# A change to a kernel

A Trainium2 kernel in raw Bass. Each change is traced through the code before it is run; then its result is given, and at the end why.

## The inputs

From the reference program:

~~~python
kernel_name = 'mk_audio_tower_d1_tok_audfeat512_r4_466a31'
~~~

The reference program's inputs, by name, type and shape:

~~~text
x: float32 [8, 750, 128]
L0_tok_W1: float32 [128, 512]
L0_tok_b1: float32 [512]
L0_tok_W2: float32 [512, 512]
L0_tok_b2: float32 [512]
L0_tok_W3: float32 [512, 1]
L0_tok_b3: float32 [1]
L0_attn_norm_w: float32 [1, 1, 128]
L0_attn_w_qkv: float32 [128, 1536]
L0_attn_mem_kv: float32 [2, 8, 64, 8]
L0_attn_w_out: float32 [512, 128]
L0_attn_b_out: float32 [128]
L0_attn_out_norm_w: float32 [1, 1, 128]
L0_ffn_switch_w: float32 [16, 128]
L0_ffn_switch_b: float32 [16]
L0_ffn_expert_w: float32 [16, 128, 128]
L0_ffn_expert_b: float32 [16, 128]
~~~

## The kernel

This version passes the check below. Parts that the changes do not touch are left out, as marked.

~~~python
from contextlib import ExitStack
import numpy as np
import concourse.bass as bass
from concourse import mybir
F32 = mybir.dt.float32
F32R = mybir.dt.float32r
BF16 = mybir.dt.bfloat16
U32 = mybir.dt.uint32
I32 = mybir.dt.int32
ALU = mybir.AluOpType
ACT = mybir.ActivationFunctionType
AX = mybir.AxisListType
class Counted:
    def __init__(self, sem, per):
        self.sem, self.per = sem, per
    def count(self, b, k):
        return b * self.per + k
def after(eng, counted, b, k):
    eng.wait_ge(counted.sem, counted.count(b, k))
def audio_tower(nc, x, W1, b1, W2, b2, W3, b3, norm_w, w_qkv, mem_kv, w_out, b_out, out_norm_w,
                switch_w, switch_b, expert_w, expert_b, out):
    B, T, C = x.shape
    H = W1.shape[1]
    G = T // 2
    TP = 125
    TJ, GJ = T // TP, G // TP
    HK = H // 128
    HALF = T // 2
    HP = HALF + 1
    HEADS, D = mem_kv.shape[1], mem_kv.shape[2]
    NM = mem_kv.shape[3]
    HID = HEADS * D
    PAIRS = HID // 128
    NK = G + NM
    KEYS = [slice(a, min(a + 128, NK)) for a in range(0, NK, 128)]
    TOKS = [slice(a, min(a + 128, G)) for a in range(0, G, 128)]
    KJ = len(KEYS)
    MEM = G - TOKS[-1].start
    E = switch_w.shape[0]
    CAP = int(1.2 * B * G / E)
    N = (B - 1) * G
    TS = 120
    ROOM = 2 * TS
    SLOTS = E * ROOM
    EPS = 1e-5
    ROOT_C = float(C) ** 0.5
    LAST = B - 1
    GATHERED_FIRST = 3
    with ExitStack() as ctx:
        def sb(name, shape, dt=F32):
            return ctx.enter_context(nc.sbuf_tensor(name, shape, dt))
        def counted(name, per):
            return Counted(ctx.enter_context(nc.semaphore(name)), per)
        def sem(name):
            return ctx.enter_context(nc.semaphore(name))
        slot_x = nc.dram_tensor("slot_x", [SLOTS + N, C], F32, kind="Internal").ap()
        slot_y = nc.dram_tensor("slot_y", [SLOTS, C], F32, kind="Internal").ap()
        psA = [ctx.enter_context(nc.psum_tensor(f"psA{i}", [128, 512], F32)) for i in range(2)]
        psB = [ctx.enter_context(nc.psum_tensor(f"psB{i}", [128, 512], F32)) for i in range(2)]
        psC = [ctx.enter_context(nc.psum_tensor(f"psC{i}", [128, 512], F32)) for i in range(4)]
        ident = sb("ident", [128, 128])
# ... lines 62 to 79 left out
        Wqh = sb("Wqh", [C, 3 * HID], F32R); Wql = sb("Wql", [C, 3 * HID], F32R)
        mkv = sb("mkv", [128, 2, PAIRS, NM])
# ... lines 82 to 104 left out
        A = sb("A", [TP, TJ, G])
# ... lines 106 to 110 left out
        xn = sb("xn", [TP, GJ, C])
        xh = sb("xh", [C, G + 1], F32R); xl = sb("xl", [C, G + 1], F32R)
        v = sb("v", [128, KJ, HID])
        qm = sb("qm", [TP, GJ, HEADS])
        qa = sb("qa", [128, GJ, HID])
        q = qa[0:TP]
        Wqf = qa[:].rearrange("p j d -> p (j d)")
        qsum = sb("qsum", [TP, GJ * HEADS])
        rq = sb("rq", [TP, GJ * HEADS])
        nkm = sb("nkm", [128, PAIRS])
        ek = sb("ek", [128, PAIRS, NK])
        ksum = sb("ksum", [128, PAIRS])
        rk = sb("rk", [128, PAIRS])
        kT = sb("kT", [128, KJ, HID])
        qT = sb("qT", [128, GJ, PAIRS, TP])
        cbd = sb("cbd", [128, PAIRS, 128])
        m = sb("m", [128, PAIRS, C])
        o = sb("o", [TP, GJ, C])
        osq = sb("osq", [TP, GJ, C])
        ss = sb("ss", [TP, GJ])
# ... lines 131 to 167 left out
        only = [t[:, i * G:(i + 1) * G] for t in wide for i in range(t.shape[1] // G)][0:E]
        IN_QT = qT.shape[1] * qT.shape[2] * qT.shape[3] // G
# ... lines 170 to 176 left out
        s_prep = sem("s_prep")
# ... lines 178 to 185 left out
        c_l2 = counted("c_l2", 6); c_b2 = counted("c_b2", 6); c_g2 = counted("c_g2", 6); c_z = counted("c_z", 6)
        c_nz = counted("c_nz", 1); c_sig = counted("c_sig", 1); c_s = counted("c_s", 2); c_scan = counted("c_scan", 1); c_cs = counted("c_cs", 1)
        c_rt = counted("c_rt", 1); c_csn = counted("c_csn", 1)
        c_rel = counted("c_rel", 1); c_clip = counted("c_clip", 1); c_warp = counted("c_warp", 1)
        c_h = counted("c_h", 1); c_hres = counted("c_hres", 1); c_bn = counted("c_bn", 3); c_mv = counted("c_mv", 1)
        c_var = counted("c_var", 2); c_rs1 = counted("c_rs1", 1); c_sc = counted("c_sc", 4)
        c_xn = counted("c_xn", 1); c_xnt = counted("c_xnt", 1); c_xh = counted("c_xh", 1); c_xl = counted("c_xl", 1)
        c_v = counted("c_v", 3); c_vc = counted("c_vc", 3)
        c_q = counted("c_q", 3); c_qm = counted("c_qm", 3); c_qs = counted("c_qs", 3)
        c_k = counted("c_k", 4); c_km = counted("c_km", 4); c_ke = counted("c_ke", 4)
        c_qe = counted("c_qe", 3); c_qsum = counted("c_qsum", 1); c_rq = counted("c_rq", 1); c_qn = counted("c_qn", 1)
        c_kt = counted("c_kt", 3); c_kta = counted("c_kta", 3)
        c_qt = counted("c_qt", 3); c_qtc = counted("c_qtc", 3)
        c_ctx = counted("c_ctx", 1); c_cba = counted("c_cba", 1); c_cbd = counted("c_cbd", 1)
        c_m = counted("c_m", 1); c_rk = counted("c_rk", 1); c_ms = counted("c_ms", 1)
        c_fin = counted("c_fin", 1); c_o = counted("c_o", 1); c_ss = counted("c_ss", 3); c_rs2 = counted("c_rs2", 1); c_ro = counted("c_ro", 2)
        c_on = counted("c_on", 3); c_h2 = counted("c_h2", 1)
        c_bn2 = counted("c_bn2", 3); c_mv2 = counted("c_mv2", 1); c_var2 = counted("c_var2", 1); c_rs3 = counted("c_rs3", 1); c_xf = counted("c_xf", 1)
        c_xft = counted("c_xft", 1); c_xfc = counted("c_xfc", 1); c_lg = counted("c_lg", 1); c_lb = counted("c_lb", 1)
# ... lines 205 to 214 left out
        ROW_ORDER = list(range(GATHERED_FIRST)) + [LAST] + list(range(GATHERED_FIRST, LAST))
        block = ctx.enter_context(nc.Block())
        def bank_xf(b):
            return psC[2] if row_is(b, LAST) else psA[1]
        def bank_lg(b):
            return psC[3] if row_is(b, LAST) else psA[0]
        def bank_pos(b):
            return psB[1] if row_is(b, LAST - 1) else psC[1]
        def row_is(b, row):
            return isinstance(b, int) and b == row
        def ends(b):
            return row_is(b, LAST - 1) or row_is(b, LAST)
        def bank_warp(b):
            return psA[0] if row_is(b, LAST) else psC[2]
        def bank_xn(b):
            return psB[1] if row_is(b, LAST) else psC[1]
        def bank_vq(b, j):
            return psB[0] if row_is(b, LAST) and j == 2 else psC[(2 + j) % 4]
        def h2_slot(j):
            return j % 4
        def h2_before(j):
            return j + 4 if j < 2 else j
        def half_cols(j):
            c = (j % GJ) * TP
            return j // GJ, slice(c, c + TP)
        def before(b):
            return None if isinstance(b, int) and b == 0 else b - 1
        def has_next(m):
            return not isinstance(m, int) or m < LAST
        def pipeline(eng, step, ending, setup):
            def rows(i):
                return [b if 0 <= b < B else None for b in (i + 1, i, i - 1, i - 2)]
# ... lines 247 to 258 left out
            def load_tokens(b, prev):
                if prev is not None:
                    after(sp, c_xt, prev, 2)
                    after(sp, c_dx, prev, 1)
                sp.dma_start(xt[:], x[bass.ds(b, 1)].rearrange("o (j p) c -> p (o j) c", p=TP)).then_inc(c_x.sem, 16)
            def load_next_tokens(b, prev):
                if prev is not None:
                    after(sp, c_dx, prev, 1)
                sp.dma_start(xs[:, 0:TJ - 1, :],
                             x[bass.ds(b, 1), 1:1 + (TJ - 1) * TP].rearrange("o (j p) c -> p (o j) c", p=TP)).then_inc(c_xs.sem, 16)
                sp.dma_start(xs[0:TP - 1, TJ - 1, :],
                             x[bass.ds(b, 1), 1 + (TJ - 1) * TP:T].rearrange("o p c -> p (o c)")).then_inc(c_xs.sem, 16)
# ... lines 271 to 316 left out
        def _(pool):
# ... lines 318 to 350 left out
            def differences(b, prev):
                after(pool, c_x, b, 16)
                after(pool, c_xs, b, 32)
                if prev is not None:
                    after(pool, c_warp, prev, 1)
                pool.tensor_tensor(dx[:], xt[:], xs[:], ALU.subtract).then_inc(c_dx.sem, 1)
            def sigmoid_pow(b, prev):
                after(pool, c_nz, b, 1)
                if prev is not None:
                    after(pool, c_s, prev, 1)
                pool.tensor_tensor(sg[:, 1], euler[:], sg[:, 0], ALU.pow).then_inc(c_sig.sem, 1)
            def norm1(b, prev):
                after(pool, c_var, b, 2)
                if prev is not None:
                    after(pool, c_sc, prev, 4)
                pool.tensor_tensor(rs1[:, 2:4], rs1[:, 0:2], half[:], ALU.pow).then_inc(c_rs1.sem, 1)
            def norm2(b, prev):
                after(pool, c_ss, b, 3)
                if prev is not None:
                    after(pool, c_ro, prev, 1)
                pool.tensor_tensor(rs2[:, 0], ss[:], p_half, ALU.pow).then_inc(c_rs2.sem, 1)
            def norm3(b, prev):
                after(pool, c_var2, b, 1)
                if prev is not None:
                    after(pool, c_xf, prev, 1)
                pool.tensor_tensor(rs3[:, 1], rs3[:, 0], m_half, ALU.pow).then_inc(c_rs3.sem, 1)
            def counts(b, prev):
                if prev is not None:
                    after(pool, c_cnt, prev, 4)
                    after(pool, c_pos, prev, 1)
                pool.tensor_copy(cnt[:, 0, :], cnt[:, GJ, :]).then_inc(c_cnt.sem, 1)
                after(pool, c_oh, b, 1)
                for j in range(GJ):
                    after(pool, c_cnt, b, j + 1)
                    pool.tensor_tensor(cnt[:, j + 1, :], cnt[:, j, :], oh[:, j, :], ALU.add).then_inc(c_cnt.sem, 1)
            def scatter(b, prev):
# ... lines 387 to 408 left out
                for j in range(GJ):
                    pool.indirect_dma_start(out=slot_x, out_offset=bass.IndirectOffsetOnAxis(ap=idx_s[:, j:j + 1], axis=0),
                                            in_=xf[:, j, :], in_offset=None,
                                            bounds_check=SLOTS + N - 1, oob_is_err=True).then_inc(c_sct.sem, 16)
            def step(m, f, k, r):
                if f is not None:
# ... lines 415 to 426 left out
            def ending(f, k, r):
                if f is not None:
                    sigmoid_pow(f, before(f))
                if r is not None and r < LAST:
                    scatter(r, before(r))
                if f is not None:
                    norm1(f, before(f))
                if k is not None:
                    norm2(k, before(k))
                    norm3(k, before(k))
                    counts(k, before(k))
# ... lines 438 to 442 left out
            for b in range(LAST):
                for j in range(GJ):
                    pool.indirect_dma_start(out=yg[b][:, j, :], out_offset=None, in_=slot_y,
                                            in_offset=bass.IndirectOffsetOnAxis(ap=idx_g[:, b * GJ + j:b * GJ + j + 1], axis=0),
                                            bounds_check=SLOTS - 1, oob_is_err=True).then_inc(s_yg[b], 16)
        @block.scalar
        def _(act):
            def copy(out_, in_):
                return nc.scalar.activation(out_, in_, ACT.Copy)
            def x_hi(b, prev, i):
                after(act, c_xt, b, i + 1)
                if prev is not None:
                    after(act, c_l1, prev, 8)
                copy(xTh[:, i, 0:HALF], psA[i][:, 0:HALF]).then_inc(c_xth.sem, 1)
            def gelu1(b, prev, i, k):
                n = i * HK + k
                after(act, c_l1, b, n + 1)
                if prev is not None and k == 0:
                    after(act, c_h1l, prev, i + 1)
                nc.scalar.activation(h1[:, k, i, :], psA[n % 2][:, 0:HP], ACT.Gelu, bias=b1c[:, k:k + 1]).then_inc(c_g1.sem, 1)
            def gelu2(b, j):
                after(act, c_b2, b, j + 1)
                slot = h2b[:, h2_slot(j), :]
                nc.scalar.activation(slot, slot, ACT.Gelu).then_inc(c_g2.sem, 1)
            def take_h(b, prev):
                after(act, c_warp, b, 1)
                if prev is not None:
                    after(act, c_xn, prev, 1)
                    after(act, c_hres, prev, 1)
                copy(h[:].rearrange("p j c -> p (j c)"), bank_warp(b)[0:TP, 0:GJ * C]).then_inc(c_h.sem, 1)
            def xn_hi(b, prev):
                after(act, c_xnt, b, 1)
                if prev is not None:
                    after(act, c_k, prev, 4)
                copy(xh[:, 0:G], bank_xn(b)[:, 0:G]).then_inc(c_xh.sem, 1)
            def take_v(b, prev, j):
                after(act, c_v, b, j + 1)
                if prev is not None:
                    after(act, c_ctx, prev, 1)
                n = TOKS[j].stop - TOKS[j].start
                copy(v[0:n, j, :], bank_vq(b, j)[0:n, :]).then_inc(c_vc.sem, 1)
            def query_exp(b, j):
                after(act, c_qs, b, j + 1)
                nc.scalar.activation(q[:, j, :], q[:, j, :], ACT.Exp).then_inc(c_qe.sem, 1)
            def key_exp(b, prev, p):
                after(act, c_km, b, p + 1)
                if prev is not None and p == 0:
                    after(act, c_kt, prev, KJ)
                    after(act, c_rk, prev, 1)
                nc.scalar.activation(ek[:, p, :], psC[(1 + p) % 4][:, 0:NK], ACT.Exp, bias=nkm[:, p:p + 1],
                                     accum_out=ksum[:, p:p + 1]).then_inc(c_ke.sem, 1)
            def route_exp(b, prev):
                after(act, c_ls, b, 1)
                nc.scalar.activation(le[:].rearrange("p j e -> p (j e)"), le[:].rearrange("p j e -> p (j e)"),
                                     ACT.Exp).then_inc(c_le.sem, 1)
            def take_kt(b, prev, j):
                after(act, c_kt, b, j + 1)
                if prev is not None:
                    after(act, c_ctx, prev, 1)
                n = KEYS[j].stop - KEYS[j].start
                copy(kT[0:n, j, :], psC[j][0:n, :]).then_inc(c_kta.sem, 1)
            def take_qt(b, prev, j):
                after(act, c_qt, b, j + 1)
                if prev is not None:
                    after(act, c_fin, prev, 1)
                copy(qT[:, j, :, :].rearrange("p a t -> p (a t)"), psC[j][:, 0:PAIRS * TP]).then_inc(c_qtc.sem, 1)
            def take_ctx(b, prev):
                after(act, c_ctx, b, 1)
                if prev is not None:
                    after(act, c_m, prev, 1)
                copy(cbd[D:128, :, D:128], psC[0][D:128, :].rearrange("p (a d) -> p a d", a=PAIRS)[:, :, D:128]).then_inc(c_cba.sem, 1)
                if ends(b):
                    copy(cbd[0:D, :, 0:D], psC[0][0:D, :].rearrange("p (a d) -> p a d", a=PAIRS)[:, :, 0:D]).then_inc(c_cbd.sem, 1)
            def take_xft(b, prev):
                after(act, c_xft, b, 1)
                if prev is not None:
                    after(act, c_lg, prev, 1)
                copy(xfT[:], bank_xf(b)[:, 0:G]).then_inc(c_xfc.sem, 1)
            def setup():
                act.wait_ge(s_prept, 1)
                copy(mvT[:], psC[0][0:NM, 0:HID]).then_inc(s_prepc, 1)
                act.wait_ge(s_prept, 2)
                copy(swT[:], psC[1][:, 0:E]).then_inc(s_prepc, 1)
                for i in range(4):
                    act.wait_ge(s_prept, 3 + i)
                    copy(ewT[:, 4 * i:4 * i + 4, :], psC[2 + i % 2][:].rearrange("p (e f) -> p e f", e=4)).then_inc(s_prepc, 1)
                act.wait_ge(s_prepc, 1)
                act.dma_start(v[MEM:MEM + NM, KJ - 1, :], mvT[:]).then_inc(s_mem, 16)
            def x_hi_next(m):
                if has_next(m):
                    for i in range(2):
                        x_hi(m + 1, m, i)
            def take_tokens(p):
                act.wait_ge(s_ext, p + 1)
                if p == 0:
                    after(act, c_kt, LAST, KJ)
                if p >= 2:
                    act.wait_ge(s_ey, p - 1)
                copy(sxT[:, p % 2, :], psA[p % 2][:, 0:2 * ROOM]).then_inc(s_exc, 1)
            def step(m, f, k, r):
                if m is not None:
                    gelu1(m, before(m), 0, 0)
                    gelu1(m, before(m), 0, 1)
                if f is not None:
                    gelu2(f, 5)
                if k is not None:
# ... lines 549 to 584 left out
                if f is not None:
                    query_exp(f, 1)
                    query_exp(f, 2)
                    for p in range(3):
                        key_exp(f, before(f), p)
                if m is not None:
                    x_hi_next(m)
                if f is not None:
                    key_exp(f, before(f), 3)
                if k is not None:
                    route_exp(k, before(k))
                if m is not None:
                    gelu2(m, 4)
            def ending(f, k, r):
                if f is not None:
                    gelu2(f, 5)
                if k is not None:
                    for j in range(KJ):
                        take_kt(k, before(k), j)
# ... lines 604 to 620 left out
                    for p in range(4, E // 2):
                        take_tokens(p)
                if k is not None:
                    take_xft(k, before(k))
                if f is not None:
                    for j in range(GJ):
                        query_exp(f, j)
                    for p in range(PAIRS):
                        key_exp(f, before(f), p)
                if k is not None:
                    route_exp(k, before(k))
            for i in range(2):
                x_hi(0, None, i)
            act.wait_ge(s_b1, 16)
            pipeline(act, step, ending, setup)
        @block.tensor
        def _(pe):
            mm = nc.tensor.matmul
            def split(ps, wh, wl, mh, ml):
                mm(ps, wh, ml, start=True, stop=False)
                mm(ps, wl, mh, start=False, stop=False)
                return mm(ps, wh, mh, start=False, stop=True)
            def x_transposed(b, prev, i, k):
                after(pe, c_x, b, 16)
                if prev is not None:
                    after(pe, c_g1, prev, 7 + i)
                if k is not None:
                    after(pe, c_lb if i == 0 else c_xfc, k, 1)
                for j in range(GJ):
                    last = nc.tensor.transpose(psA[i][:, j * TP:(j + 1) * TP], xt[:, GJ * i + j, :], ident[0:TP, 0:TP])
                last.then_inc(c_xt.sem, 1)
            def layer1(b, prev, i, k):
                n = i * HK + k
                after(pe, c_xtl, b, i + 1)
                if n < 2:
                    after(pe, c_xtl, b, n + 1)
                else:
                    after(pe, c_g1, b, n - 1)
                w = slice(k * 128, (k + 1) * 128)
                split(psA[n % 2][:, 0:HP], W1h[:, w], W1l[:, w], xTh[:, i, :], xTl[:, i, :]).then_inc(c_l1.sem, 1)
            def layer2(b, prev, j):
                i, cols = half_cols(j)
                after(pe, c_h1l, b, i + 1)
                if prev is None and j == 0:
                    pe.wait_ge(s_prep, 4)
                if j >= 2:
                    after(pe, c_b2, b, j - 1)
# ... lines 668 to 676 left out
            def sums(b, prev):
                if prev is None:
                    pe.wait_ge(s_prepc, 6)
                after(pe, c_s, b, 2)
                after(pe, c_scan, b, 1)
                if prev is not None:
                    after(pe, c_ke, prev, PAIRS)
                mm(psC[3][0:TP, 0:TJ + 1], tri[:], sx[:], start=True, stop=False)
                mm(psC[3][0:TP, 0:TJ + 1], ones[0:TP, 0:TP], pre[:], start=False, stop=True).then_inc(c_cs.sem, 1)
            def warp(b, prev):
                after(pe, c_clip, b, 1)
                after(pe, c_dx, b, 1)
                if row_is(b, LAST):
                    after(pe, c_g1, b, 7)
                elif prev is not None:
                    after(pe, c_qtc, prev, 3)
                for g in range(GJ):
                    for j in range(TJ):
                        last = mm(bank_warp(b)[0:TP, g * C:(g + 1) * C], A[:, j, g * TP:(g + 1) * TP], dx[:, j, :],
                                  start=j == 0, stop=j == TJ - 1)
                last.then_inc(c_warp.sem, 1)
            def xn_transposed(b, prev):
                after(pe, c_xn, b, 1)
                if row_is(b, LAST):
                    after(pe, c_b2, b, TJ)
                elif prev is not None:
                    after(pe, c_ms, prev, 1)
                for j in range(GJ):
                    last = nc.tensor.transpose(bank_xn(b)[:, j * TP:(j + 1) * TP], xn[:, j, :], ident[0:TP, 0:TP])
                last.then_inc(c_xnt.sem, 1)
            def values(b, prev, j):
                after(pe, c_xl, b, 1)
                if prev is None:
                    pe.wait_ge(s_prep, N_PREP)
                if j == 0 and row_is(b, LAST):
                    after(pe, c_qtc, prev, 3)
# ... lines 713 to 721 left out
                ps = bank_vq(b, j)[0:cols.stop - cols.start, :]
                split(ps, xh[:, cols], xl[:, cols], Wqh[:, w], Wql[:, w]).then_inc(c_v.sem, 1)
            def queries(b, prev, j):
                after(pe, c_vc, b, j + 1)
                ps = bank_vq(b, j)[0:TP, :]
                cols, w = slice(j * TP, (j + 1) * TP), slice(0, HID)
                split(ps, xh[:, cols], xl[:, cols], Wqh[:, w], Wql[:, w]).then_inc(c_q.sem, 1)
            def keys(b, prev, p):
                if p >= 1:
                    after(pe, c_qs, b, p)
                else:
                    after(pe, c_xl, b, 1)
                if row_is(b, LAST) and p in (0, 3):
                    after(pe, c_ms if p == 0 else c_o, b - 1, 1)
                bank = psC[(1 + p) % 4]
                w = slice(HID + p * 128, HID + (p + 1) * 128)
                split(bank[:, 0:G + 1], Wqh[:, w], Wql[:, w], xh[:], xl[:])
                mm(bank[:, G:NK], ident[:], mkv[:, 0, p, :], start=True, stop=True).then_inc(c_k.sem, 1)
            def k_transposed(b, prev, j):
                after(pe, c_ke, b, 4)
                if j == 1 and prev is not None:
                    after(pe, c_pp, prev, 1)
                n = KEYS[j].stop - KEYS[j].start
                for p in range(PAIRS):
                    last = nc.tensor.transpose(psC[j][0:n, p * 128:(p + 1) * 128], ek[:, p, KEYS[j]], ident[:])
                last.then_inc(c_kt.sem, 1)
            def q_transposed(b, prev, j):
                after(pe, c_qn, b, 1)
                after(pe, c_kta, b, j + 1)
                if ends(b) and j == 0:
                    after(pe, c_cba, b, 1)
                    after(pe, c_cbd, b, 1)
                for p in range(PAIRS):
                    last = nc.tensor.transpose(psC[j][:, p * TP:(p + 1) * TP], q[:, j, p * 128:(p + 1) * 128],
                                               ident[0:TP, 0:TP])
                last.then_inc(c_qt.sem, 1)
# ... lines 758 to 770 left out
            def fold(b, prev):
                after(pe, c_cba, b, 1)
                after(pe, c_cbd, b, 1)
                after(pe, c_qtc, b, 2)
                for p in range(PAIRS):
                    last = mm(psC[1][:, p * C:(p + 1) * C], cbd[:, p, :], wo[:, p, :], start=True, stop=True)
                last.then_inc(c_m.sem, 1)
            def attend(b, prev):
                after(pe, c_ms, b, 1)
                after(pe, c_qtc, b, 3)
                for j in range(GJ):
                    for p in range(PAIRS):
                        last = mm(psC[0][0:TP, j * C:(j + 1) * C], qT[:, j, p, :], m[:, p, :], start=p == 0, stop=p == PAIRS - 1)
                last.then_inc(c_fin.sem, 1)
            def xf_transposed(b, m):
                after(pe, c_xf, b, 1)
                if m is not None:
                    after(pe, c_g1, m, 8)
                if row_is(b, LAST):
                    after(pe, c_qtc, b, 3)
                for j in range(GJ):
                    last = nc.tensor.transpose(bank_xf(b)[:, j * TP:(j + 1) * TP], xf[:, j, :], ident[0:TP, 0:TP])
                last.then_inc(c_xft.sem, 1)
            def logits(b, m):
                after(pe, c_xfc, b, 1)
                if m is not None:
                    after(pe, c_g1, m, 7)
                if row_is(b, LAST - 1):
                    after(pe, c_h, LAST, 1)
                if row_is(b, LAST):
                    after(pe, c_ke, b, PAIRS)
                for j in range(GJ):
                    last = mm(bank_lg(b)[0:TP, j * E:(j + 1) * E], xfT[:, j * TP:(j + 1) * TP], swT[:], start=True, stop=True)
                last.then_inc(c_lg.sem, 1)
            def positions(b, f):
                after(pe, c_oh, b, 1)
                after(pe, c_cnt, b, 4)
                if row_is(b, LAST - 1):
                    after(pe, c_xl, f, 1)
                elif f is not None:
                    after(pe, c_ke, f, 1)
                ps = bank_pos(b)[0:TP, 0:GJ * E]
                mm(ps, tri_b[:], oh[:].rearrange("p j e -> p (j e)"), start=True, stop=False)
                mm(ps, ones_b[:], cnt[:, 0:GJ, :].rearrange("p j e -> p (j e)"), start=False, stop=True).then_inc(c_pos.sem, 1)
            def setup():
                pe.wait_ge(s_wr, 16 * N_WR)
# ... lines 817 to 827 left out
            def x_next(m, k):
                if has_next(m):
                    for i in range(2):
                        x_transposed(m + 1, m, i, k)
# ... lines 832 to 858 left out
            def chosen_on_rows():
                pe.wait_ge(s_rmw, 1)
                for j in range(GJ):
                    last = nc.tensor.transpose(psC[2][:, j * TP:(j + 1) * TP], rmw[:, j, :], ident[0:TP, 0:TP])
                last.then_inc(s_rmt, 1)
# ... lines 864 to 992 left out
            pe.wait_ge(s_const, 2)
            pe.wait_ge(s_prep, 2)
            pipeline(pe, step, ending, setup)
        @block.vector
        def _(dve):
            vec = nc.vector
            def setup():
                dve.wait_ge(s_wr, 16 * N_WR)
                vec.tensor_scalar(Wqf, Wqf, nwc[:, 0:1], ROOT_C, ALU.mult, ALU.mult).then_inc(s_prep, 1)
                vec.tensor_scalar(onr[:], onr[:], ROOT_C, None, ALU.mult).then_inc(s_prep, 1)
                dve.wait_ge(s_prep, 6)
                vec.tensor_copy(Wqh[:], Wqf).then_inc(s_prep, 1)
                dve.wait_ge(s_prep, 7)
                vec.tensor_tensor(Wql[:], Wqf, Wqh[:], ALU.subtract).then_inc(s_prep, 1)
                dve.wait_ge(s_const, N_CONST)
                dve.wait_ge(s_prep, N_PREP)
            def x_lo(b, prev, i):
                after(dve, c_xth, b, i + 1)
                if prev is not None:
                    after(dve, c_l1, prev, 8)
                vec.tensor_tensor(xTl[:, i, 0:HALF], psA[i][:, 0:HALF], xTh[:, i, 0:HALF], ALU.subtract).then_inc(c_xtl.sem, 1)
            def split_h1(b, prev, i):
                after(dve, c_g1, b, HK * (i + 1))
                if prev is not None:
                    after(dve, c_l2, prev, GJ * (i + 1))
                vec.tensor_copy(h1h[:, :, i, :], h1[:, :, i, :]).then_inc(c_h1h.sem, 1)
                after(dve, c_h1h, b, i + 1)
                vec.tensor_tensor(h1l[:, :, i, :], h1[:, :, i, :], h1h[:, :, i, :], ALU.subtract).then_inc(c_h1l.sem, 1)
            def bias2(b, prev, j):
                after(dve, c_l2, b, j + 1)
                if j >= 4:
                    after(dve, c_z, b, j - 3)
                elif prev is not None:
                    after(dve, c_z, prev, h2_before(j) + 1)
                vec.tensor_tensor(h2b[:, h2_slot(j), :], psB[j % 2][0:TP, :], b2r[:], ALU.add).then_inc(c_b2.sem, 1)
            def dot3(b, prev, j):
                after(dve, c_g2, b, j + 1)
                if prev is not None and j == 0:
                    after(dve, c_nz, prev, 1)
                vec.tensor_tensor_reduce(h2b[:, h2_slot(j), :], h2b[:, h2_slot(j), :], W3r[:], 1.0, 0.0, ALU.mult, ALU.add,
                                         z[:, j:j + 1]).then_inc(c_z.sem, 1)
            def minus_z(b, prev):
                after(dve, c_z, b, TJ)
                if prev is not None:
                    after(dve, c_sig, prev, 1)
                vec.tensor_scalar(sg[:, 0], z[:], b3r[:, 0:1], -1.0, ALU.add, ALU.mult).then_inc(c_nz.sem, 1)
            def scan(b, prev):
                after(dve, c_sig, b, 1)
                if prev is not None:
                    after(dve, c_s, prev, 2)
                vec.tensor_scalar(sg[:, 2], sg[:, 1], 1.0, None, ALU.add).then_inc(c_s.sem, 1)
                after(dve, c_s, b, 1)
                if prev is not None:
                    after(dve, c_cs, prev, 1)
                vec.reciprocal(sx[:, 0:TJ], sg[:, 2]).then_inc(c_s.sem, 1)
                after(dve, c_s, b, 2)
                vec.tensor_tensor_scan(pre[:, 1:TJ + 1], ones[0:TP, 0:TJ], sx[:, 0:TJ], 0.0, ALU.mult, ALU.add).then_inc(c_scan.sem, 1)
            def lengths(b, prev):
                after(dve, c_cs, b, 1)
                vec.reciprocal(rt[:], psC[3][0:TP, TJ:TJ + 1]).then_inc(c_rt.sem, 1)
                after(dve, c_rt, b, 1)
                if prev is not None:
                    after(dve, c_rel, prev, 1)
                vec.tensor_scalar(cs[:], psC[3][0:TP, 0:TJ], rt[:, 0:1], float(G), ALU.mult, ALU.mult).then_inc(c_csn.sem, 1)
            def warp_weights(b, prev):
                after(dve, c_csn, b, 1)
                if prev is not None:
                    after(dve, c_warp, prev, 1)
                for j in range(TJ):
                    last = vec.tensor_scalar(A[:, j, :], neg_g[:], cs[:, j:j + 1], 0.0, ALU.add, ALU.max)
                last.then_inc(c_rel.sem, 1)
                after(dve, c_rel, b, 1)
                vec.tensor_scalar(A[:, :, 0:G - 1], A[:, :, 0:G - 1], 1.0, None, ALU.min).then_inc(c_clip.sem, 1)
            def keep_h(b, prev):
                after(dve, c_h, b, 1)
                if prev is not None:
                    after(dve, c_h2, prev, 1)
                vec.tensor_copy(hres[:], h[:]).then_inc(c_hres.sem, 1)
            def moments1(b, prev):
# ... lines 1072 to 1080 left out
                if prev is not None:
                    after(dve, c_rs1, prev, 1)
                vec.tensor_scalar(rs1[:, 0], mv1[:, :, 1], EPS, None, ALU.add).then_inc(c_var.sem, 1)
                vec.tensor_scalar(rs1[:, 1], mv1[:, :, 1], float(C), None, ALU.mult).then_inc(c_var.sem, 1)
            def normal1(b, prev):
# ... lines 1086 to 1089 left out
                after(dve, c_sc, b, 1)
                vec.tensor_scalar(rs1[:, 5], rs1[:, 4], 1e-12, None, ALU.max).then_inc(c_sc.sem, 1)
                after(dve, c_sc, b, 2)
                vec.reciprocal(rs1[:, 6], rs1[:, 5]).then_inc(c_sc.sem, 1)
# ... lines 1094 to 1102 left out
            def xn_lo(b, prev):
                after(dve, c_xh, b, 1)
                vec.tensor_tensor(xl[:, 0:G], bank_xn(b)[:, 0:G], xh[:, 0:G], ALU.subtract).then_inc(c_xl.sem, 1)
            def query_max(b, prev, j):
                after(dve, c_q, b, j + 1)
                ps = bank_vq(b, j)[0:TP, :].rearrange("p (h d) -> p h d", h=HEADS)
                vec.tensor_reduce(qm[:, j, :], ps, AX.X, ALU.max).then_inc(c_qm.sem, 1)
                after(dve, c_qm, b, j + 1)
                if prev is not None:
                    after(dve, c_qt, prev, 3)
                vec.tensor_tensor(q[:, j, :].rearrange("p (h d) -> p h d", h=HEADS), ps,
                                  qm[:, j, :].unsqueeze(2).to_broadcast([TP, HEADS, D]), ALU.subtract).then_inc(c_qs.sem, 1)
            def key_max(b, prev, p):
                after(dve, c_k, b, p + 1)
                if prev is not None:
                    after(dve, c_ke, prev, 4)
                vec.tensor_reduce(nkm[:, p:p + 1], psC[(1 + p) % 4][:, 0:NK], AX.X, ALU.max, negate=True).then_inc(c_km.sem, 1)
            q3 = q.rearrange("p j (h d) -> p (j h) d", d=D)
            def query_sum(b, prev):
                after(dve, c_qe, b, GJ)
                if prev is not None:
                    after(dve, c_rq, prev, 1)
                vec.tensor_reduce(qsum[:], q3, AX.X, ALU.add).then_inc(c_qsum.sem, 1)
                after(dve, c_qsum, b, 1)
                vec.reciprocal(rq[:], qsum[:]).then_inc(c_rq.sem, 1)
            def query_norm(b, prev):
                after(dve, c_rq, b, 1)
                vec.scalar_tensor_tensor(q3, q3, float(D) ** -0.5, rq[:].unsqueeze(2).to_broadcast([TP, GJ * HEADS, D]),
                                         ALU.mult, ALU.mult).then_inc(c_qn.sem, 1)
            def take_ctx(b, prev):
                after(dve, c_ctx, b, 1)
                if prev is not None:
                    after(dve, c_m, prev, 1)
                vec.tensor_copy(cbd[0:D, :, 0:D], psC[0][0:D, :].rearrange("p (a d) -> p a d", a=PAIRS)[:, :, 0:D]).then_inc(c_cbd.sem, 1)
            def key_sum(b, prev):
                after(dve, c_ke, b, 4)
                if prev is not None:
                    after(dve, c_ms, prev, 1)
                vec.reciprocal(rk[:], ksum[:]).then_inc(c_rk.sem, 1)
            def take_m(b, prev):
                after(dve, c_m, b, 1)
                after(dve, c_rk, b, 1)
                if prev is not None:
                    after(dve, c_fin, prev, 1)
                vec.tensor_tensor(m[:], psC[1][:].rearrange("p (a c) -> p a c", a=PAIRS),
                                  rk[:].unsqueeze(2).to_broadcast([128, PAIRS, C]), ALU.mult).then_inc(c_ms.sem, 1)
            def out_norm(b, prev):
                after(dve, c_fin, b, 1)
                if prev is not None:
                    after(dve, c_on, prev, 3)
                vec.tensor_tensor(o[:], psC[0][0:TP, 0:GJ * C].rearrange("p (j c) -> p j c", j=GJ),
                                  bor[:].unsqueeze(1).to_broadcast([TP, GJ, C]), ALU.add).then_inc(c_o.sem, 1)
                after(dve, c_o, b, 1)
                if prev is not None:
# ... lines 1157 to 1161 left out
            def residual(b, prev):
                after(dve, c_ss, b, 3)
                after(dve, c_rs2, b, 1)
                if prev is not None:
                    after(dve, c_on, prev, 3)
                vec.tensor_scalar(rs2[:, 1], rs2[:, 0], 1e-12, None, ALU.max).then_inc(c_ro.sem, 1)
                after(dve, c_ro, b, 1)
                vec.reciprocal(rs2[:, 2], rs2[:, 1]).then_inc(c_ro.sem, 1)
# ... lines 1170 to 1174 left out
                if prev is not None:
                    after(dve, c_base, prev, 3)
                vec.tensor_tensor(h2[:], hres[:], osq[:], ALU.add).then_inc(c_h2.sem, 1)
            def moments2(b, prev):
                after(dve, c_h2, b, 1)
# ... lines 1180 to 1187 left out
                if prev is not None:
                    after(dve, c_rs3, prev, 1)
                vec.tensor_scalar(rs3[:, 0], mv2[:, :, 1], EPS, None, ALU.add).then_inc(c_var2.sem, 1)
            def normal2(b, prev):
                after(dve, c_mv2, b, 1)
                after(dve, c_rs3, b, 1)
                if prev is not None:
                    after(dve, c_xft, prev, 1)
                    after(dve, c_sct, prev, 48)
                    after(dve, c_base, prev, 3)
                for j in range(GJ):
                    last = vec.tensor_scalar(xf[:, j, :], h2[:, j, :], mv2[:, j, 0:1], rs3[:, 1, j:j + 1], ALU.subtract, ALU.mult)
                last.then_inc(c_xf.sem, 1)
            def take_logits(b, prev):
                after(dve, c_lg, b, 1)
                if prev is not None:
                    after(dve, c_ls, prev, 1)
                vec.tensor_tensor(lg[:], bank_lg(b)[0:TP, 0:GJ * E].rearrange("p (j e) -> p j e", j=GJ),
                                  swbr[:].unsqueeze(1).to_broadcast([TP, GJ, E]), ALU.add).then_inc(c_lb.sem, 1)
            def route(b, prev):
                after(dve, c_lb, b, 1)
                vec.tensor_reduce(mx[:], lg[:], AX.X, ALU.max).then_inc(c_mx.sem, 1)
                after(dve, c_mx, b, 1)
                mxb = mx[:].unsqueeze(2).to_broadcast([TP, GJ, E])
                rkb = rank[:].unsqueeze(1).to_broadcast([TP, GJ, E])
                vec.tensor_tensor(eq[:], lg[:], mxb, ALU.is_equal).then_inc(c_eq.sem, 1)
                if prev is not None:
                    after(dve, c_sume, prev, 1)
                vec.tensor_tensor(le[:], lg[:], mxb, ALU.subtract).then_inc(c_ls.sem, 1)
                after(dve, c_eq, b, 1)
                vec.tensor_tensor(eq[:], eq[:], rkb, ALU.mult).then_inc(c_eq.sem, 1)
                after(dve, c_eq, b, 2)
                if prev is not None:
                    after(dve, c_idx, prev, 1)
                vec.tensor_reduce(rm[:], eq[:], AX.X, ALU.max).then_inc(c_rm.sem, 1)
                after(dve, c_rm, b, 1)
                if prev is not None:
                    after(dve, c_cnt, prev, 4)
                    after(dve, c_pos, prev, 1)
                vec.tensor_tensor(oh[:], rkb, rm[:].unsqueeze(2).to_broadcast([TP, GJ, E]), ALU.is_equal).then_inc(c_oh.sem, 1)
            def place_in_expert(b, prev):
                after(dve, c_pos, b, 1)
                vec.tensor_tensor(pp[:], bank_pos(b)[0:TP, 0:GJ * E].rearrange("p (j e) -> p j e", j=GJ), oh[:], ALU.mult).then_inc(c_pp.sem, 1)
                after(dve, c_pp, b, 1)
                if prev is not None:
                    after(dve, c_idx, prev, 2)
                vec.tensor_reduce(pos[:], pp[:], AX.X, ALU.add).then_inc(c_pp.sem, 1)
                after(dve, c_pp, b, 2)
                if prev is not None:
                    after(dve, c_idx, prev, 4)
                    after(dve, c_ck, prev, 1)
                vec.tensor_scalar(keep[:], pos[:], float(CAP), None, ALU.is_le).then_inc(c_keep.sem, 1)
            def probability(b, prev):
                after(dve, c_le, b, 1)
                vec.tensor_reduce(sume[:], le[:], AX.X, ALU.add).then_inc(c_sume.sem, 1)
                after(dve, c_sume, b, 1)
                vec.reciprocal(rp[:], sume[:]).then_inc(c_rp.sem, 1)
            def keep_base(b, prev):
                after(dve, c_rp, b, 1)
                after(dve, c_keep, b, 1)
                ckb = ck[:, bass.ds(b * GJ, GJ)]
                vec.tensor_tensor(ckb, keep[:], rp[:], ALU.mult).then_inc(c_ck.sem, 1)
                after(dve, c_ck, b, 1)
                vec.tensor_tensor(nk[:], rp[:], ckb, ALU.subtract).then_inc(c_ck.sem, 1)
                after(dve, c_ck, b, 2)
                for j in range(GJ):
                    vec.scalar_tensor_tensor(base[:, bass.ds(b * GJ + j, 1), :].rearrange("p o c -> p (o c)"), xf[:, j, :], nk[:, j:j + 1], h2[:, j, :],
                                             ALU.mult, ALU.add).then_inc(c_base.sem, 1)
            def x_lo_next(m):
                if has_next(m):
                    for i in range(2):
                        x_lo(m + 1, m, i)
            def expert_bias(p):
                if p == 0:
                    dve.wait_ge(s_eb, 16)
                    after(dve, c_h1l, LAST, 2)
                    after(dve, c_warp, LAST, 1)
                dve.wait_ge(s_ey, p + 1)
                pair = slice(2 * p, 2 * p + 2)
                ps = psB[p % 2][:].rearrange("p (e c) -> p e c", c=C)
                vec.tensor_tensor(ya[:, pair, :], ps[0:TS, 0:2, :], ebr[0:TS, pair, :], ALU.add)
                vec.tensor_tensor(yb[:, pair, :], ps[0:TS, 2:4, :], ebr[0:TS, pair, :], ALU.add).then_inc(s_eyb, 1)
            def spread_choice():
                after(dve, c_rm, LAST, 1)
                after(dve, c_h2, LAST, 1)
                vec.tensor_copy(rmw[:], rm[:].unsqueeze(2).to_broadcast([TP, GJ, C])).then_inc(s_rmw, 1)
            def only_own():
                dve.wait_ge(s_rmt, 1)
                after(dve, c_fin, LAST, 1)
                after(dve, c_ctx, LAST, 1)
                vec.tensor_scalar(ohT, psC[2][0:E, 0:G], rank_e[:, 0:1], None, ALU.is_equal).then_inc(s_only, 1)
                after(dve, c_xfc, LAST, 1)
                for e in range(E):
                    if e == IN_QT:
                        dve.wait_ge(s_eyb, E // 2)
                    vec.scalar_tensor_tensor(only[e], psC[2][:, 0:G], float(E - e), xfT[:], ALU.is_equal, ALU.mult).then_inc(s_only, 1)
            def finish_row(b):
                if b < LAST:
                    dve.wait_ge(s_yg[b], 16 * GJ)
                    y = [yg[b][:, j, :] for j in range(GJ)]
                else:
                    dve.wait_ge(s_dense, 1)
                    y = [ps[0:TP, 0:C] for ps in (psC[0], psC[1], psC[3])]
                    after(dve, c_xt, LAST, 2)
                    after(dve, c_dx, LAST, 1)
                after(dve, c_base, b, 3)
                for j in range(GJ):
                    i = b * GJ + j
                    last = vec.scalar_tensor_tensor(yg[b][:, j, :], y[j], ck[:, i:i + 1], base[:, i, :], ALU.mult, ALU.add)
                last.then_inc(s_res, 1)
            def step(m, f, k, r):
# ... lines 1299 to 1354 left out
                if m is not None:
                    dot3(m, before(m), 3)
                if f is not None:
                    key_max(f, before(f), 0)
                if k is not None:
                    take_logits(k, before(k))
                if f is not None:
                    for p in range(1, PAIRS):
                        key_max(f, before(f), p)
                if k is not None:
                    route(k, before(k))
                if m is not None:
                    x_lo_next(m)
                    bias2(m, before(m), 4)
                    bias2(m, before(m), 5)
                if k is not None:
                    place_in_expert(k, before(k))
            def ending(f, k, r):
                if k is not None:
# ... lines 1374 to 1429 left out
                    query_max(f, before(f), 2)
                if k == LAST:
                    spread_choice()
                if k is not None:
                    place_in_expert(k, before(k))
                if f is not None:
                    key_max(f, before(f), 0)
                    for p in range(1, PAIRS):
                        key_max(f, before(f), p)
                if k == LAST:
                    only_own()
                if r == LAST:
                    for b in range(GATHERED_FIRST):
                        finish_row(b)
                    finish_row(LAST)
            dve.wait_ge(s_w1, 16)
            vec.tensor_copy(W1h[:], W1f[:]).then_inc(s_prep, 1)
            dve.wait_ge(s_prep, 1)
            vec.tensor_tensor(W1l[:], W1f[:], W1h[:], ALU.subtract).then_inc(s_prep, 1)
            for i in range(2):
                x_lo(0, None, i)
            dve.wait_ge(s_w2, 16)
            vec.tensor_copy(W2h[:], W2f).then_inc(s_prep, 1)
            dve.wait_ge(s_prep, 3)
            vec.tensor_tensor(W2l[:], W2f, W2h[:], ALU.subtract).then_inc(s_prep, 1)
            dve.wait_ge(s_w3, 32)
            pipeline(dve, step, ending, setup)
            for b in range(GATHERED_FIRST, LAST):
                finish_row(b)
N_CONST = 17
N_WR = 12
N_PREP = 8
_INS = ['x', 'L0_tok_W1', 'L0_tok_b1', 'L0_tok_W2', 'L0_tok_b2', 'L0_tok_W3', 'L0_tok_b3', 'L0_attn_norm_w',
        'L0_attn_w_qkv', 'L0_attn_mem_kv', 'L0_attn_w_out', 'L0_attn_b_out', 'L0_attn_out_norm_w',
        'L0_ffn_switch_w', 'L0_ffn_switch_b', 'L0_ffn_expert_w', 'L0_ffn_expert_b']
def kernel(**inputs):
    import concourse.bacc as _bacc
    from concourse.bass_utils import run_bass_kernel_spmd as _run
    nc = _bacc.Bacc("TRN2", target_bir_lowering=False, num_devices=1)
    arrays, args = {}, []
    for name in _INS:
        a = np.ascontiguousarray(inputs[name])
        arrays[f"in_{name}"] = a
        args.append(nc.dram_tensor(f"in_{name}", a.shape, mybir.dt.from_np(a.dtype), kind="ExternalInput").ap())
    rows, tokens, channels = inputs["x"].shape
    args.append(nc.dram_tensor("out_0", (rows, tokens // 2, channels), F32, kind="ExternalOutput").ap())
# ... lines 1476 to 1479 left out
~~~

## The check

Each version is built for the chip and then run in the instruction-level simulator with its race detector on. The run must end, and the outputs must be finite and agree with the reference within bounds. A version can fail by a data race, a semaphore race, a deadlock, NaN or inf, wrong values, a read of memory that it has not written, or a refusal by the build. The simulator fills memory that was never written with NaN and refuses most reads of bytes that still belong to an earlier tile.

## Change 1, to the kernel above

~~~diff
--- before.py
+++ after.py
@@ -117,7 +117,11 @@
         Wqf = qa[:].rearrange("p j d -> p (j d)")
         qsum = sb("qsum", [TP, GJ * HEADS])
         rq = sb("rq", [TP, GJ * HEADS])
+        nkt = sb("nkt", [128, PAIRS])
         nkm = sb("nkm", [128, PAIRS])
+        nmm = sb("nmm", [128, PAIRS])
+        em = sb("em", [128, PAIRS, NM])
+        kst = sb("kst", [128, 2, PAIRS])
         ek = sb("ek", [128, PAIRS, NK])
         ksum = sb("ksum", [128, PAIRS])
         rk = sb("rk", [128, PAIRS])
@@ -192,7 +196,7 @@
         c_xn = counted("c_xn", 1); c_xnt = counted("c_xnt", 1); c_xh = counted("c_xh", 1); c_xl = counted("c_xl", 1)
         c_v = counted("c_v", 3); c_vc = counted("c_vc", 3)
         c_q = counted("c_q", 3); c_qm = counted("c_qm", 3); c_qs = counted("c_qs", 3)
-        c_k = counted("c_k", 4); c_km = counted("c_km", 4); c_ke = counted("c_ke", 4)
+        c_k = counted("c_k", 4); c_km = counted("c_km", 4); c_kmm = counted("c_kmm", 1); c_em = counted("c_em", 1); c_ke = counted("c_ke", 4); c_kme = counted("c_kme", 1); c_ks = counted("c_ks", 2)
         c_qe = counted("c_qe", 3); c_qsum = counted("c_qsum", 1); c_rq = counted("c_rq", 1); c_qn = counted("c_qn", 1)
         c_kt = counted("c_kt", 3); c_kta = counted("c_kta", 3)
         c_qt = counted("c_qt", 3); c_qtc = counted("c_qtc", 3)
@@ -485,12 +489,16 @@
                 after(act, c_qs, b, j + 1)
                 nc.scalar.activation(q[:, j, :], q[:, j, :], ACT.Exp).then_inc(c_qe.sem, 1)
             def key_exp(b, prev, p):
-                after(act, c_km, b, p + 1)
+                if p == 0:
+                    after(act, c_kmm, b, 1)
                 if prev is not None and p == 0:
                     after(act, c_kt, prev, KJ)
-                    after(act, c_rk, prev, 1)
-                nc.scalar.activation(ek[:, p, :], psC[(1 + p) % 4][:, 0:NK], ACT.Exp, bias=nkm[:, p:p + 1],
-                                     accum_out=ksum[:, p:p + 1]).then_inc(c_ke.sem, 1)
+                    after(act, c_ks, prev, 2)
+                nc.scalar.activation(ek[:, p, 0:G], psC[(1 + p) % 4][:, 0:G], ACT.Exp, bias=nkm[:, p:p + 1],
+                                     accum_out=kst[:, 0, p:p + 1]).then_inc(c_ke.sem, 1)
+            def memory_exp(b):
+                after(act, c_em, b, 1)
+                nc.scalar.activation(ek[:, :, G:NK], em[:], ACT.Exp).then_inc(c_kme.sem, 1)
             def route_exp(b, prev):
                 after(act, c_ls, b, 1)
                 nc.scalar.activation(le[:].rearrange("p j e -> p (j e)"), le[:].rearrange("p j e -> p (j e)"),
@@ -536,6 +544,7 @@
                 act.wait_ge(s_ext, p + 1)
                 if p == 0:
                     after(act, c_kt, LAST, KJ)
+                    after(act, c_ks, LAST, 2)
                 if p >= 2:
                     act.wait_ge(s_ey, p - 1)
                 copy(sxT[:, p % 2, :], psA[p % 2][:, 0:2 * ROOM]).then_inc(s_exc, 1)
@@ -591,6 +600,7 @@
                     x_hi_next(m)
                 if f is not None:
                     key_exp(f, before(f), 3)
+                    memory_exp(f)
                 if k is not None:
                     route_exp(k, before(k))
                 if m is not None:
@@ -627,6 +637,7 @@
                         query_exp(f, j)
                     for p in range(PAIRS):
                         key_exp(f, before(f), p)
+                    memory_exp(f)
                 if k is not None:
                     route_exp(k, before(k))
             for i in range(2):
@@ -735,10 +746,10 @@
                     after(pe, c_ms if p == 0 else c_o, b - 1, 1)
                 bank = psC[(1 + p) % 4]
                 w = slice(HID + p * 128, HID + (p + 1) * 128)
-                split(bank[:, 0:G + 1], Wqh[:, w], Wql[:, w], xh[:], xl[:])
-                mm(bank[:, G:NK], ident[:], mkv[:, 0, p, :], start=True, stop=True).then_inc(c_k.sem, 1)
+                split(bank[:, 0:G + 1], Wqh[:, w], Wql[:, w], xh[:], xl[:]).then_inc(c_k.sem, 1)
             def k_transposed(b, prev, j):
                 after(pe, c_ke, b, 4)
+                after(pe, c_kme, b, 1)
                 if j == 1 and prev is not None:
                     after(pe, c_pp, prev, 1)
                 n = KEYS[j].stop - KEYS[j].start
@@ -1005,6 +1016,7 @@
                 dve.wait_ge(s_prep, 7)
                 vec.tensor_tensor(Wql[:], Wqf, Wqh[:], ALU.subtract).then_inc(s_prep, 1)
                 dve.wait_ge(s_const, N_CONST)
+                vec.tensor_reduce(nmm[:], mkv[:, 0], AX.X, ALU.max, negate=True).then_inc(s_prep, 1)
                 dve.wait_ge(s_prep, N_PREP)
             def x_lo(b, prev, i):
                 after(dve, c_xth, b, i + 1)
@@ -1114,9 +1126,16 @@
                                   qm[:, j, :].unsqueeze(2).to_broadcast([TP, HEADS, D]), ALU.subtract).then_inc(c_qs.sem, 1)
             def key_max(b, prev, p):
                 after(dve, c_k, b, p + 1)
-                if prev is not None:
-                    after(dve, c_ke, prev, 4)
-                vec.tensor_reduce(nkm[:, p:p + 1], psC[(1 + p) % 4][:, 0:NK], AX.X, ALU.max, negate=True).then_inc(c_km.sem, 1)
+                vec.tensor_reduce(nkt[:, p:p + 1], psC[(1 + p) % 4][:, 0:G], AX.X, ALU.max, negate=True).then_inc(c_km.sem, 1)
+            def memory_max(b, prev):
+                after(dve, c_km, b, PAIRS)
+                if prev is not None:
+                    after(dve, c_ke, prev, PAIRS)
+                vec.tensor_tensor(nkm[:], nkt[:], nmm[:], ALU.min).then_inc(c_kmm.sem, 1)
+                after(dve, c_kmm, b, 1)
+                if prev is not None:
+                    after(dve, c_kme, prev, 1)
+                vec.tensor_tensor(em[:], mkv[:, 0], nkm[:].unsqueeze(2).to_broadcast([128, PAIRS, NM]), ALU.add).then_inc(c_em.sem, 1)
             q3 = q.rearrange("p j (h d) -> p (j h) d", d=D)
             def query_sum(b, prev):
                 after(dve, c_qe, b, GJ)
@@ -1135,7 +1154,12 @@
                     after(dve, c_m, prev, 1)
                 vec.tensor_copy(cbd[0:D, :, 0:D], psC[0][0:D, :].rearrange("p (a d) -> p a d", a=PAIRS)[:, :, 0:D]).then_inc(c_cbd.sem, 1)
             def key_sum(b, prev):
-                after(dve, c_ke, b, 4)
+                after(dve, c_kme, b, 1)
+                vec.tensor_reduce(kst[:, 1, :], ek[:, :, G:NK], AX.X, ALU.add).then_inc(c_ks.sem, 1)
+                after(dve, c_ke, b, PAIRS)
+                after(dve, c_ks, b, 1)
+                vec.tensor_tensor(ksum[:], kst[:, 0, :], kst[:, 1, :], ALU.add).then_inc(c_ks.sem, 1)
+                after(dve, c_ks, b, 2)
                 if prev is not None:
                     after(dve, c_ms, prev, 1)
                 vec.reciprocal(rk[:], ksum[:]).then_inc(c_rk.sem, 1)
@@ -1361,6 +1385,7 @@
                 if f is not None:
                     for p in range(1, PAIRS):
                         key_max(f, before(f), p)
+                    memory_max(f, before(f))
                 if k is not None:
                     route(k, before(k))
                 if m is not None:
@@ -1436,6 +1461,7 @@
                     key_max(f, before(f), 0)
                     for p in range(1, PAIRS):
                         key_max(f, before(f), p)
+                    memory_max(f, before(f))
                 if k == LAST:
                     only_own()
                 if r == LAST:
@@ -1458,7 +1484,7 @@
                 finish_row(b)
 N_CONST = 17
 N_WR = 12
-N_PREP = 8
+N_PREP = 9
 _INS = ['x', 'L0_tok_W1', 'L0_tok_b1', 'L0_tok_W2', 'L0_tok_b2', 'L0_tok_W3', 'L0_tok_b3', 'L0_attn_norm_w',
         'L0_attn_w_qkv', 'L0_attn_mem_kv', 'L0_attn_w_out', 'L0_attn_b_out', 'L0_attn_out_norm_w',
         'L0_ffn_switch_w', 'L0_ffn_switch_b', 'L0_ffn_expert_w', 'L0_ffn_expert_b']
~~~

### Trace

**1. Hunks in order.**
- New SBUF: `nkt`, `nmm` ([128, PAIRS]), `em` ([128, PAIRS, NM]) and `kst` ([128, 2, PAIRS]).
- New semaphores: `c_kmm`, `c_em`, `c_kme` (1 per row) and `c_ks` (2 per row).
- `key_exp`: waits `c_kmm` at p = 0, waits `c_ks` of prev instead of `c_rk`, reads bank columns 0:G, accumulates into `kst[:, 0, p]`.
- New `memory_exp`: `em` into `ek[:, :, G:NK]`.
- `take_tokens(0)`: adds a `c_ks` wait.
- `memory_exp(f)` is called in `step` and `ending`, after `key_exp` 3.
- `keys`: loses the identity matmul into G:NK, so `split` carries `c_k`.
- `k_transposed`: adds a `c_kme` wait.
- DVE `setup`: writes `nmm` with a ninth `s_prep`; `N_PREP` becomes 9.
- `key_max`: writes `nkt` from columns 0:G and drops its `c_ke` wait.
- New `memory_max`, writing `nkm` and `em`.
- `key_sum`: two added instructions before the reciprocal.
- `memory_max(f)` is called in DVE `step` and `ending`.

**2. Arithmetic.** TP = 125 and GJ = 3 (the `c_sct` count of 48 is 16·3), so G = 375. `mkv` holds PAIRS pairs, and `c_km` with 4 per row gives PAIRS = 4. `nkt` is -max over tokens and `nmm` is -max over memory, so `ALU.min` gives -max over both, the old `nkm`. `em = mkv + nkm`, then Exp, equals the old Exp of the identity product with that bias. `ksum` is the token sum from `accum_out` plus the memory sum from `tensor_reduce`. The values agree up to rounding.

**3. Does any reader still want bank columns G:NK?** `split` writes 0:G+1, which is 376 columns. `key_max` and `key_exp` now stop at G, so column G is written and not read. `ek[:, :, G:NK]` is written by `memory_exp` before `k_transposed` reads it through `KEYS[2]`, by `after(pe, c_kme, b, 1)`.

**4. `nmm` and `s_prep`.** Increments on DVE: W1h, W1l, W2h, W2l give 4; Wqf and onr give 6; Wqh 7; Wql 8; `nmm` 9. The waits at 6 and 7 keep their meaning, and `N_PREP` = 9 is reached by the new reduce. Is `mkv` loaded by then? The load line is omitted. DVE has passed `s_wr` at 16·N_WR and `s_const` at `N_CONST`; PE previously read `mkv` behind its own `s_wr` wait and `s_prep`. DVE itself waits `s_prep` 9 before any `memory_max`, closing the read of `nmm`.

**5. DVE hazards, row 0, then row b.**
- The four `key_max` writes of `nkt` are waited for by `after(dve, c_km, b, PAIRS)` (4 at row 0, 8 at row 1).
- `nkm` is read by the `em` add after `after(dve, c_kmm, b, 1)`. The Trainium skill says a same-engine read after write on VectorE needs such a wait, and it is present.
- Can `key_max` of row b overwrite `nkt` under row b-1's min? DVE already waited for that min's `c_kmm`.
- `nkm` rewritten: `key_exp` of b-1 is done by `c_ke` prev PAIRS. The `em` add of b-1 also read it. `key_sum(b-1)` waited on `c_kme`, which follows `c_em`. It must precede on DVE, because the printed tail from `key_max` onward contains no `key_sum`.
- `em` rewritten: `c_kme` prev.

**6. `key_sum` and ACT.** `kst[:, 1]` is written, then `c_ks` 1 is waited for, then the add, then `c_ks` 2, then the reciprocal. `ksum` overwritten under the previous reciprocal? `take_m` of prev waited on `c_rk`. Row b's `key_exp` at p = 0 waits `c_ks` prev 2, so both `kst[:, 0]` and the memory columns of `ek` have been read. `c_kt` prev KJ covers the transposes. Both waits stand ahead of `memory_exp` on ACT as well.

**7. PSUM banks.** Keys use banks 1, 2, 3, 0. `key_exp` now waits only at p = 0, but `c_kmm` follows all four `c_km`, each following its `c_k`. So no DVE read remains in these banks when ACT starts. Could a bank be overwritten while waiting longer? `positions` on psC[1] waits `c_ke` f 1; for row LAST-1 it uses psB[1]. `sums` on psC[3] waits `c_ke` PAIRS. `k_transposed` waits `c_ke` 4. `logits` of LAST waits `c_ke` PAIRS. `warp` on psC[2] waits `c_qtc`, behind `c_kt`. Each overwrite still follows its reader.

**8. Deadlock in `step`.** ACT now holds `key_exp` 0 until keys 1 to 3 exist. Does keys 1 to 3 depend on anything behind `key_exp` 0 on ACT?
- `keys(f, 3)` waits `c_qs` 3, from `query_max`, needing no Exp.
- `positions(k)` waits `c_ke` f 1, now dependent on `keys(f, 3)`. It also needs `c_oh`, from `route(k)`, which DVE runs after `key_max` 3. Hence a live base already requires `keys(f, 3)` ahead of `positions(k)` on PE, and `memory_max` precedes `route`.
- DVE's `take_logits(k)` needs `take_xft`, which is absent from the ACT tail, so it lies before the key Exps.
- `x_hi_next(m)` now also waits for `memory_max`. Its consumer `x_lo_next` follows `key_max` 3 and `memory_max` on DVE anyway. `layer2(m, 5)` needs only four `c_b2`, not `bias2` 4.
- `memory_max` itself waits on finished prev-row work.

No cycle appears.

**9. `ending`.** For f = LAST, DVE runs `place_in_expert(k)`, four `key_max`, then `memory_max`. ACT runs query Exps, key Exps, `memory_exp`, `route_exp(k)`. A consumer of `c_le` before `memory_max` would already have stalled behind the old key Exps. This closes on DVE program order.

**10. `take_tokens(0)`.** Its `c_kt` wait suggests `sxT` shares storage with `ek`; since `key_sum` now reads `ek`, the added `c_ks` LAST 2 protects that read. Could it stall? `key_sum(LAST)` needs only earlier-trip Exps plus DVE work ahead of it. A cycle would need `expert_bias` ahead of `key_sum(LAST)`; DVE's `ending` body is partly omitted, so that order is unseen. No printed line shows such a cycle.

**11. Legality and space.** ACT and DVE operands are fp32 SBUF or PSUM. Every new instruction has at most one PSUM input. The 3-D broadcast form is already used for `rk`. `memory_exp` uses Exp, already resident. The SBUF growth is four small per-pair tensors; the total cannot be formed. Four semaphores are added; each is incremented by one engine in order.

**12. Weighing.** The riskiest new access is `key_sum`'s DVE read of `ek[:, :, G:NK]`, against the next row's Exp and the later token storage. It is closed by `after(act, c_ks, prev, 2)` and `after(act, c_ks, LAST, 2)`. The remaining doubt is the unseen position of `key_sum(LAST)` relative to the expert work, where a hang would be the failure. The forecast is a pass.

Verdict before the run: it passes the check (chance of passing: 84 in 100).

### Result

The version passed the check. It also gave the right result on a Trainium2 chip.

## Why change 1 passed

A near version failed with a data race:

~~~text
RaceCondition: Single-core race (core 0)
WRITE(ek) without proper synchronization with prior op READ(ek) which is DVE instruction #866, but this WRITE is only synchronized with DVE instructions through #865.
Prior Instruction I-5783 : DVE TensorReduce wait:S[c_kme]>=8 out=[dt.float32@kst_set+4:[[8, 128], [1, 4]]] in=[dt.float32@ek_set+375:[[1532, 128], [383, 4], [1, 8]]] op=AluOpType.add axis=AxisListType.X  update:S[c_ks]++1
Current Instruction I-1393 : ACT Activation wait:S[c_kt]>=24 out=[dt.float32@ek_set:[[1532, 128], [1, 480]]] in=[dt.float32@psA0_set:[[512, 128], [1, 480]], 0, 1, 0] func=ActivationFunctionType.Copy  update:S[s_exc]++1
~~~

From that version to this one:

~~~diff
--- before.py
+++ after.py
@@ -545,4 +545,5 @@
                 if p == 0:
                     after(act, c_kt, LAST, KJ)
+                    after(act, c_ks, LAST, 2)
                 if p >= 2:
                     act.wait_ge(s_ey, p - 1)
~~~

The easiest place to break was storage used twice. The near version's message shows the `sxT` copy of `take_tokens(0)` writing `ek_set`: 480 elements per partition from element 0. The change makes `key_sum` read `ek[:, :, G:NK]` on DVE. The message gives that read as 8 elements at 375 with step 383, so 375 to 382 lie inside the copy's 0 to 479.

In the kernel before the change, `key_sum` read `ksum`, not `ek`. The printed readers of `ek` were PE's transposes, and `after(act, c_kt, LAST, KJ)` covered them. That wait (24 = 7·3 + 3) says nothing about the DVE reduce, which is what the near version's race reports.

The differing line is `after(act, c_ks, LAST, 2)`, which waits for 16 = 7·2 + 2. The reduce gives the first `c_ks` of the row. The add gives the second, behind `after(dve, c_ks, b, 1)`, so at 16 the reduce has completed. Between rows, `after(act, c_ks, prev, 2)` does the same for the next Exp into `ek`.

The rule comes from the message and code: a write by one engine must wait for every other engine that still reads those bytes. The Trainium skill agrees that engines are ordered only through semaphores.

The trace in hindsight. The forecast was right. Steps 6 and 10 decided it, and step 12 named the same read and both waits. Step 10 inferred from `c_kt` that `sxT` lies on `ek`; the near version's message confirms it. Steps 5, 8 and 10 rested on left-out lines for the place of `key_sum`, of `take_xft` and of the expert work. The pass settles the doubt about a hang for this build, and the chip run gave the right result. The load of `mkv` ahead of the `nmm` reduce, left open in step 4, is settled in the same way.

To carry over. When a change makes another engine read a buffer whose storage is later reused, check that the reuse waits for that new reader's completion as well as for the earlier readers.
